# A change to a kernel

A Trainium2 kernel in Tile for eight cores. Each change is traced through the code before it is run; then its result is given, and at the end why.

## The inputs

From the reference program:

~~~python
kernel_name = 'mk_audio_tower_d1_tok_audfeat512_r4_81dd2d'
~~~

The reference program's inputs, by name, type and shape, before any split over the cores:

~~~text
x: bfloat16 [32, 125, 24]
L0_tok_W: bfloat16 [128, 120]
L0_tok_b: bfloat16 [128]
L0_tok_gamma: bfloat16 [128]
L0_tok_beta: bfloat16 [128]
L0_attn_Wq: bfloat16 [128, 128]
L0_attn_bq: bfloat16 [128]
L0_attn_Wk: bfloat16 [128, 128]
L0_attn_bk: bfloat16 [128]
L0_attn_Wv: bfloat16 [128, 128]
L0_attn_bv: bfloat16 [128]
L0_attn_Wo: bfloat16 [128, 128]
L0_attn_bo: bfloat16 [128]
L0_ffn_gate_w: bfloat16 [16, 128]
L0_ffn_re_w1: bfloat16 [16, 128, 512]
L0_ffn_re_b1: bfloat16 [16, 512]
L0_ffn_re_w2: bfloat16 [16, 512, 128]
L0_ffn_re_b2: bfloat16 [16, 128]
L0_ffn_se_w1: bfloat16 [2, 128, 512]
L0_ffn_se_b1: bfloat16 [2, 512]
L0_ffn_se_w2: bfloat16 [2, 512, 128]
L0_ffn_se_b2: bfloat16 [2, 128]
~~~

## The kernel

This version passes the check below.

~~~python
import contextlib
import ml_dtypes
import numpy as np
import concourse.bass as bass
import concourse.tile as tile
from concourse import mybir
from concourse.masks import make_identity
BF = mybir.dt.bfloat16
F32 = mybir.dt.float32
ACTF = mybir.ActivationFunctionType
OP = mybir.AluOpType
AX = mybir.AxisListType
T, NB, NT, H, F, E, SH = 121, 4, 484, 128, 512, 16, 2
PN = 2 * T
NE = E + SH
ALL8 = [list(range(8))]
def input_shard_spec():
    return {"x": (("core_a", "core_b", "hbm"), None, None)}
def _consts():
    p = np.arange(128)
    ident = np.eye(128, dtype=np.float32)
    cols = np.zeros((128, 8), np.float32)
    cols[:, 0] = (p // 16) % 2 == 0
    cols[:, 1] = (p // 16) % 2 == 1
    cols[:, 2] = -(p % 32 == 16).astype(np.float32)
    cols[:, 3] = -(p % 32 == 0).astype(np.float32)
    cols[:, 4] = p == 127
    cols[:, 5] = -0.5 * (p != 127)
    a = np.concatenate([cols, 2 * ident], 1).astype(ml_dtypes.bfloat16)
    blk = (p[:, None] // 16 == p[None, :] // 16).astype(np.float32)
    cen = ident - 1.0 / 128
    cen0 = cen.copy()
    cen0[:, 127] = 0.0
    mean = np.full((128, 128), 1.0 / 128, np.float32)
    b = np.concatenate([blk, cen, cen0, mean], 1).astype(ml_dtypes.bfloat16)
    return a, b
def kernel(tc, ins, outs):
    nc = tc.nc
    V, S, G, PE = nc.vector, nc.scalar, nc.gpsimd, nc.tensor
    out = outs[0]
    ca_np, cb_np = _consts()
    ca_d = nc.inline_tensor(ca_np, name="ca_tab")
    cb_d = nc.inline_tensor(cb_np, name="cb_tab")
    ET = mybir.EngineType
    with contextlib.ExitStack() as st:
        st.enter_context(tc.manual_schedule(engines={ET.PE, ET.Activation, ET.DVE, ET.SP, ET.Pool}))
        cp = st.enter_context(tc.sbuf_pool(name="const", bufs=1))
        wp = st.enter_context(tc.sbuf_pool(name="weights", bufs=1))
        idt = cp.tile([128, 128], BF, name="idt")
        make_identity(nc, idt[:])
        idb = idt[:]
        fr = cp.tile([T, NB, 120], BF, name="fr")
        def ldx(i):
            nc.sync.dma_start(out=fr[:, 2 * i : 2 * i + 2, :], in_=bass.AP(ins["x"][:, :, :].tensor, 6000 * i, [[24, T], [3000, 2], [1, 120]]))
        ldx(0)
        wc = cp.tile([128, 120], BF, name="wc")
        nc.scalar.dma_start(out=wc[:], in_=ins["L0_tok_W"][:, :])
        ldx(1)
        ca = cp.tile([128, 136], BF, name="ca")
        idb2 = ca[:, 8:136]
        vecs = cp.tile([128, 8], BF, name="vecs")
        def ldvec(eng, i, k):
            eng.dma_start(out=vecs[:, i : i + 1], in_=ins[k][:].rearrange("(p o) -> p o", o=1))
        ldvec(nc.scalar, 0, "L0_tok_b")
        S.preload_act_table_set("natural_log_exp_and_others")
        for i, k in enumerate(("L0_tok_gamma", "L0_tok_beta", "L0_attn_bq", "L0_attn_bk", "L0_attn_bv", "L0_attn_bo")):
            ldvec(G, i + 1, k)
        cb = cp.tile([128, 512], BF, name="cb")
        nc.sync.dma_start(out=cb[:], in_=cb_d[:, :])
        blk, cen, cen0, onem = (cb[:, 128 * i : 128 * i + 128] for i in range(4))
        wa = cp.tile([128, 4, 128], BF, name="wa")
        for i, k in enumerate("qkvo"):
            nc.sync.dma_start(out=wa[:, i, :], in_=ins["L0_attn_W" + k][:, :])
        nc.sync.dma_start(out=ca[:], in_=ca_d[:, :])
        gw = cp.tile([16, 128], BF, name="gw")
        nc.sync.dma_start(out=gw[:], in_=ins["L0_ffn_gate_w"][:, :])
        w1 = wp.tile([128, NE, F], BF, name="w1")
        w1b = wp.tile([127, NE, F], BF, name="w1b")
        w1p = wp.tile([128, NE, F], BF, name="w1p")
        w2 = wp.tile([128, NE, 4, H], BF, name="w2")
        groups = [("se", 0, 2, 0), ("re", 0, 4, 2), ("re", 4, 8, 6), ("re", 8, 12, 10), ("re", 12, 16, 14)]
        b2 = cp.tile([128, 128], BF, name="b2")
        V.memset(b2[:], 0.0)
        def load_group(pre, lo, hi, s):
            n = hi - lo
            s1 = ins[f"L0_ffn_{pre}_w1"][lo:hi]
            nc.sync.dma_start(out=w1[:, s : s + n, :], in_=s1.rearrange("e p f -> p e f"))
            nc.sync.dma_start(
                out=w1b[:, s : s + n, :],
                in_=bass.AP(s1.tensor, lo * H * F + 127 * F, [[0, 127], [H * F, n], [1, F]]),
            )
            nc.sync.dma_start(out=w1p[127:128, s : s + n, :], in_=ins[f"L0_ffn_{pre}_b1"][lo:hi, :].rearrange("(o e) f -> o e f", o=1))
            nc.sync.dma_start(
                out=w2[:, s : s + n, :, :],
                in_=ins[f"L0_ffn_{pre}_w2"][lo:hi].rearrange("e (p c) h -> p e c h", c=4),
            )
        eps = cp.tile([128, 2], F32, name="eps")
        V.memset(eps[:, 0:1], 1e-5)
        V.memset(eps[:, 1:2], 1e-6)
        nhalf = cp.tile([128, 1], F32, name="nhalf")
        V.memset(nhalf[:], -0.5)
        eps5, eps6 = eps[:, 0:1], eps[:, 1:2]
        PT = cp.tile([128, NB, 8, 128], BF, name="PT")
        V.memset(PT[:, :, :, T:128], 0.0)
        NM = cp.tile([T, NB, 256], BF, name="NM")
        V.memset(NM[:], 0.0)
        vaug = cp.tile([T, NB, 8, 17], BF, name="vaug")
        V.memset(vaug[:], 1.0)
        gbuf = [cp.tile([128, 4, 256], BF, name=f"gb{i}") for i in range(3)]
        for g in gbuf:
            V.memset(g[:, :, PN:256], 0.0)
        p2 = st.enter_context(tc.psum_pool(name="psL2", bufs=2))
        pa = st.enter_context(tc.psum_pool(name="psA", bufs=1))
        pz = st.enter_context(tc.psum_pool(name="psZ", bufs=1))
        ps = contextlib.ExitStack()
        pb = ps.enter_context(tc.psum_pool(name="psB", bufs=2))
        pc = ps.enter_context(tc.psum_pool(name="psC", bufs=2))
        def mm(o, l, r, start=True, stop=True):
            PE.matmul(o, l, r, start=start, stop=stop)
        acc0 = pz.tile([128, 4, 128], F32, tag="z", name="acc0")
        def warm(n, w=512):
            for _ in range(n):
                mm(acc0[:].rearrange("p j h -> p (j h)")[:, 0:w], idb, cb[:, 0:w])
        hv = [slice(PN * i, PN * i + PN) for i in range(2)]
        h = cp.tile([128, NT], F32, name="h")
        st6 = cp.tile([128, 2, 6], F32, name="st6")
        fT = cp.tile([120, NB, T], BF, name="fT")
        wcT = cp.tile([120, 128], BF, name="wcT")
        vf = cp.tile([128, 8], F32, name="vf")
        cf = cp.tile([128, 8], F32, name="cf")
        idf = cp.tile([128, 128], F32, name="idf")
        me, mo, ce, co, e127, lsc = (cf[:, i : i + 1] for i in range(6))
        cg_, cbe_, bq_, bk_, _, bo_ = (vf[:, i : i + 1] for i in range(1, 7))
        fps = [pb.tile([128, 2, 128], BF, tag="s", name="fps") for q in range(2)]
        wps = pc.tile([128, 128], BF, tag="n", name="wps")
        for b in range(2):
            PE.transpose(fps[0][0:120, b, 0:T], fr[:, b, :], idb[0:T, 0:T])
        PE.transpose(wps[0:120, :], wc[:], idb)
        for b in range(2):
            PE.transpose(fps[1][0:120, b, 0:T], fr[:, 2 + b, :], idb[0:T, 0:T])
        V.tensor_copy(fT[:, 0:2, :], fps[0][0:120, :, 0:T])
        V.tensor_copy(wcT[:], wps[0:120, :])
        V.tensor_copy(vf[:, 0:1], vecs[:, 0:1])
        V.tensor_copy(fT[:, 2:4, :], fps[1][0:120, :, 0:T])
        V.tensor_copy(idf[:], idb)
        for q in range(2):
            hps = p2.tile([128, PN], F32, tag="l2", name="hps")
            mm(hps[:], wcT[:], fT[:, 2 * q : 2 * q + 2, :].rearrange("p b t -> p (b t)"))
            S.activation(h[:, hv[q]], hps[:], ACTF.Relu, bias=vf[:, 0:1])
            V.bn_stats(st6[:, q, :], h[:, hv[q]])
        V.tensor_copy(w1[0:1, 0, 0:1], st6[0:1, 1, 0:1])
        stall = cp.tile([128, 8, 12], F32, name="stall")
        with tc.collective(replica_groups=ALL8, shared_outs=[stall[:]], sems=1) as cc:
            (recv,) = cc.sems
            inc = cc.remote_dma_broadcast_einops(stall[:], st6[:].rearrange("p q s -> p (q s)"), remote_sem=recv, repeat="R p f -> S p R f")
            cc.wait_inc(recv, inc, acquire=[stall[:]])
        for g in groups:
            load_group(*g)
        nc.sync.dma_start(out=b2[0:16, :], in_=ins["L0_ffn_re_b2"][:, :])
        nc.sync.dma_start(out=b2[16:18, :], in_=ins["L0_ffn_se_b2"][:, :])
        wT = cp.tile([128, 4, 128], BF, name="wT")
        wTps = pc.tile([128, 4, 128], BF, tag="n", name="wTps")
        for i in range(4):
            PE.transpose(wTps[:, i, :], wa[:, i, :], idb)
        S.activation(wT[:], wTps[:], ACTF.Copy)
        warm(2)
        gwf = cp.tile([16, 128], F32, name="gwf")
        gm = cp.tile([16, 2], F32, name="gm")
        ceng = cp.tile([128, 128], BF, name="ceng")
        cgl = cp.tile([128, 160], BF, name="cgl")
        gwh, gwl = cgl[:, 128:144], cgl[:, 144:160]
        V.tensor_copy(vf[:, 1:3], vecs[:, 1:3])
        V.tensor_scalar(ceng[:], cen, cg_, None, OP.mult)
        V.tensor_copy(cgl[:, 0:128], cen)
        V.tensor_reduce(gm[:, 0:1], gw[:], AX.X, OP.add)
        V.tensor_scalar(gm[:, 1:2], gm[:, 0:1], 1.0 / 128, None, OP.mult)
        V.tensor_scalar(gwf[:], gw[:], gm[:, 1:2], None, OP.subtract)
        bops = pb.tile([128, 2], F32, tag="s", name="bops")
        mm(bops[:, 0:1], wT[:, 3, :], vecs[:, 5:6])
        mm(bops[:, 1:2], cen, vecs[:, 2:3])
        warm(2, 256)
        gps = pb.tile([128, 16], F32, tag="s", name="gps")
        PE.transpose(gps[:], gwf[:], idf[0:16, 0:16])
        warm(3)
        bop = cp.tile([128, 2], F32, name="bop")
        V.tensor_copy(bop[:, 1:2], bops[:, 1:2])
        mv = cp.tile([128, 2], F32, name="mv")
        V.bn_aggr(mv[:], stall[:].rearrange("p r s -> p (r s)"))
        AB = cp.tile([128, 8], F32, name="AB")
        V.tensor_scalar(AB[:, 2:3], mv[:, 1:2], 1e-5, None, OP.add)
        G.tensor_tensor(AB[:, 3:4], AB[:, 2:3], nhalf[:], OP.pow)
        yb = cp.tile([128, NT], BF, name="yb")
        aT = cp.tile([128, NT], BF, name="aT")
        for p in range(2):
            if p == 0:
                V.tensor_copy(gwh, gps[:])
                V.tensor_tensor(gwl, gps[:], gwh, OP.subtract)
            V.tensor_scalar(yb[:, hv[p]], h[:, hv[p]], mv[:, 0:1], AB[:, 3:4], OP.subtract, OP.mult)
        def norm(srcs, nm, row127, lhs, bias):
            ycs, sqs, y0s, vps, lvs, rss = [], [], [], [], [], []
            for i, src in enumerate(srcs):
                yc = pb.tile([128, PN], F32, tag="s", name="yc")
                mm(yc[:], lhs, src)
                ycs.append(yc)
            for i, src in enumerate(srcs):
                sq = cp.tile([128, PN], BF, name=f"sq{nm}{i}")
                S.activation(sq[:], ycs[i][:], ACTF.Square, **bias)
                sqs.append(sq)
                if row127:
                    y0 = pb.tile([128, PN], F32, tag="s", name="y0")
                    mm(y0[:], cen0, src)
                    y0s.append(y0)
                else:
                    y0s.append(ycs[i])
            warm(1, 256)
            for i in range(len(srcs)):
                vp = pc.tile([128, PN], F32, tag="n", name="vp")
                mm(vp[:], onem, sqs[i][:])
                lv = cp.tile([128, PN], F32, name=f"lv{nm}{i}")
                rs = cp.tile([128, PN], F32, name=f"rs{nm}{i}")
                S.activation(lv[:], vp[:], ACTF.Ln, bias=eps5)
                S.activation(rs[:], lv[:], ACTF.Exp, scale=lsc if row127 else -0.5)
                rss.append(rs)
            return y0s, rss
        y0s, rss = norm([yb[:, hv[p]] for p in range(2)], "a", False, ceng[:], dict(bias=bop[:, 1:2]))
        warm(4)
        V.tensor_copy(vf[:, 3:7], vecs[:, 3:7])
        V.tensor_tensor(bop[:, 0:1], bops[:, 0:1], bo_, OP.add)
        V.tensor_tensor(AB[:, 0:1], AB[:, 3:4], cg_, OP.mult)
        V.scalar_tensor_tensor(AB[:, 1:2], mv[:, 0:1], AB[:, 0:1], cbe_, OP.mult, OP.subtract)
        V.tensor_tensor(AB[:, 4:5], bop[:, 0:1], AB[:, 1:2], OP.subtract)
        V.tensor_copy(cf[:], ca[:, 0:8])
        zz = cp.tile([128, 128], BF, name="zz")
        V.memset(zz[:], 0.0)
        W18 = cp.tile([T, 4, 128], BF, name="W18")
        V.memset(W18[:], 0.0)
        V.memset(W18[:, :, 16:18], 0.5)
        xk = cp.tile([T, 2, 128], BF, name="xk")
        V.memset(xk[:], 1.0)
        wTs = cp.tile([128, 4, 128], BF, name="wTs")
        V.memset(wTs[:], 0.0)
        res = [cp.tile([128, n, H], BF, name=f"res{i}") for i, n in enumerate((2, 1, 1))]
        for r_ in res:
            V.memset(r_[:], 0.0)
        def ln1(p):
            V.scalar_tensor_tensor(aT[:, hv[p]], y0s[p][:], bop[:, 1:2], rss[p][:], OP.add, OP.mult)
        yres = cp.tile([128, NT], F32, name="yres")
        kT = cp.tile([128, NT], BF, name="kT")
        qT = cp.tile([128, NT], BF, name="qT")
        ks = cp.tile([128, NT], F32, name="ks")
        kr = cp.tile([128, NT], BF, name="kr")
        qh = cp.tile([128, NT], BF, name="qh")
        km = [cp.tile([128, NT], BF, name=f"km{i}") for i in range(2)]
        qm = [cp.tile([128, NT], BF, name=f"qm{i}") for i in range(2)]
        qa = [cp.tile([128, NT], BF, name=f"qa{i}") for i in range(2)]
        otok = cp.tile([T, NB, 128], BF, name="otok")
        orec = cp.tile([T, NB, 8], F32, name="orec")
        oT = cp.tile([128, NT], BF, name="oT")
        h2 = cp.tile([128, NT], F32, name="h2")
        h2b = cp.tile([128, NT], BF, name="h2b")
        h2l = cp.tile([128, NT], BF, name="h2l")
        xT = cp.tile([128, NT], BF, name="xT")
        kqs = [None, None]
        def kq_mm(p):
            kps = p2.tile([128, PN], F32, tag="l2", name="kps")
            mm(kps[:], wT[:, 1, :], aT[:, hv[p]])
            qps = pb.tile([128, PN], F32, tag="s", name="qps")
            mm(qps[:], wT[:, 0, :], aT[:, hv[p]])
            kqs[p] = (kps, qps)
        def k_relu(p):
            V.tensor_scalar(kT[:, hv[p]], kqs[p][0][:], bk_, 0.0, OP.add, OP.max)
        def ksum(p):
            ksps = pc.tile([128, PN], F32, tag="n", name="ksps")
            mm(ksps[:], blk, kT[:, hv[p]])
            S.activation(qT[:, hv[p]], kqs[p][1][:], ACTF.Relu, bias=bq_)
            S.activation(ks[:, hv[p]], ksps[:], ACTF.Ln, bias=eps6)
            S.activation(kr[:, hv[p]], ks[:, hv[p]], ACTF.Exp, scale=-1.0)
        def km_make(p):
            for i, (m, cc_) in enumerate(((me, ce), (mo, co))):
                V.tensor_scalar(km[i][:, hv[p]], kT[:, hv[p]], m, cc_, OP.mult, OP.add)
        def qm_make(p):
            V.tensor_tensor(qh[:, hv[p]], qT[:, hv[p]], kr[:, hv[p]], OP.mult)
            for i, m in enumerate((me, mo)):
                V.tensor_scalar(qm[i][:, hv[p]], qh[:, hv[p]], m, None, OP.mult)
        ln1(0)
        kq_mm(0)
        k_relu(0)
        ksum(0)
        ln1(1)
        kq_mm(1)
        k_relu(1)
        ksum(1)
        vps = []
        for p in range(2):
            vps.append(p2.tile([128, 2, 128], F32, tag="l2", name="vps"))
            for b in range(2):
                mm(vps[p][0:T, b, :], aT[:, (2 * p + b) * T : (2 * p + b + 1) * T], wT[:, 2, :])
        qm_make(0)
        km_make(0)
        for p in range(2):
            S.activation(vaug[:, 2 * p : 2 * p + 2, :, 0:16], vps[p][0:T, :, :].rearrange("p b (h d) -> p b h d", d=16), ACTF.Copy)
        S.activation(yres[:], h[:], ACTF.Identity, bias=AB[:, 4:5], scale=AB[:, 0:1])
        def scores_mm(p, g):
            sp = (pc if g % 2 else pb).tile([128, 2, 2, 128], F32, tag="n" if g % 2 else "s", name="sp")
            r = slice(32 * g, 32 * g + 32)
            for par in range(2):
                for b in range(2):
                    c = slice((2 * p + b) * T, (2 * p + b + 1) * T)
                    PE.matmul(sp[0:T, b, par, 0:T], qm[par][r, c], kT[r, c], start=True, stop=True, tile_position=(32 * g, 0))
            return sp
        def scores_max(p, g, sp):
            V.tensor_reduce(NM[:, 2 * p : 2 * p + 2, 32 * g + 16 : 32 * g + 129 : 112], sp[0:T, :, :, 0:T], AX.X, OP.max)
        def scores(p, g):
            scores_max(p, g, scores_mm(p, g))
        nmp = [None, None]
        def tmax(p):
            nmp[p] = nmps = pa.tile([128, 2, 2, 128], BF, tag="m", name="nmps")
            for par in range(2):
                for b in range(2):
                    PE.transpose(nmps[:, par, b, 0:T], NM[:, 2 * p + b, par * 128 : par * 128 + 128], idb[0:T, 0:T])
        def addmax(p):
            nmps = nmp[p]
            for par in range(2):
                V.tensor_tensor(
                    qa[par][:, hv[p]].rearrange("p (b t) -> p b t", b=2),
                    nmps[:, par, :, 0:T],
                    qm[par][:, hv[p]].rearrange("p (b t) -> p b t", b=2),
                    OP.add,
                )
        def probs(p, g):
            probs_exp(p, g, probs_mm(p, g))
        def probs_mm(p, g):
            sp = (pa if g == 2 else p2).tile([128, 2, 2, 128], F32, tag="m" if g == 2 else "l2", name="sp2")
            r = slice(32 * g, 32 * g + 32)
            for par in range(2):
                for b in range(2):
                    c = slice((2 * p + b) * T, (2 * p + b + 1) * T)
                    PE.matmul(sp[0:T, b, par, 0:T], km[par][r, c], qa[par][r, c], start=True, stop=True, tile_position=(32 * g, 0))
            return sp
        def probs_exp(p, g, sp):
            S.activation(PT[0:T, 2 * p : 2 * p + 2, 2 * g : 2 * g + 2, 0:T], sp[0:T, :, :, 0:T], ACTF.Exp)
        ops = [None, None]
        def pv(p, g):
            if g == 0:
                ops[p] = (pa if p else pc).tile([128, 2, 8, 17], F32, tag="m" if p else "n", name="ops")
            for hh in (2 * g, 2 * g + 1):
                for b in range(2):
                    mm(ops[p][:, b, hh, :], PT[0:T, 2 * p + b, hh, :], vaug[:, 2 * p + b, hh, :])
        def ao1(p):
            bs = slice(2 * p, 2 * p + 2)
            V.reciprocal(orec[:, bs, :], ops[p][0:T, :, :, 16])
            V.tensor_tensor(
                otok[:, bs, :].rearrange("p b (h d) -> p b h d", d=16),
                ops[p][0:T, :, :, 0:16],
                orec[:, bs, :].unsqueeze(3).to_broadcast([T, 2, 8, 16]),
                OP.mult,
            )
        def ao2a(p):
            otps = (pa if p else pc).tile([128, 2, 128], BF, tag="m" if p else "n", name="otps")
            for b in range(2):
                PE.transpose(otps[:, b, 0:T], otok[:, 2 * p + b, :], idb[0:T, 0:T])
            return otps
        def ao2b(p, otps):
            V.tensor_copy(oT[:, hv[p]].rearrange("c (b t) -> c b t", b=2), otps[:, :, 0:T])
        def ao2(p):
            ao2b(p, ao2a(p))
        wop = [None, None]
        def wop_mm(p):
            wop[p] = (pa if p else pc).tile([128, PN], F32, tag="m" if p else "n", name="wops")
            mm(wop[p][:], wT[:, 3, :], oT[:, hv[p]])
        def h2b_add(p):
            V.tensor_tensor(h2b[:, hv[p]], wop[p][:], yres[:, hv[p]], OP.add)
        def ao3(p):
            wop_mm(p)
            h2b_add(p)
        def h2f1(i, p=1):
            if i == 0:
                V.tensor_tensor(h2[:, hv[p]], wop[p][:], yres[:, hv[p]], OP.add)
            else:
                V.tensor_tensor(h2l[:, hv[p]], h2[:, hv[p]], h2b[:, hv[p]], OP.subtract)
        def h2f(p):
            h2f1(0, p)
            h2f1(1, p)
        def jv(t, p):
            return t[:, hv[p]].rearrange("c (j q) -> c j q" if p else "c (q j) -> c j q", j=2)
        ln = [None, None]
        def ln2b(p):
            y0, rs = ln[p]
            V.scalar_tensor_tensor(
                xT[:, hv[p]].rearrange("c (j q) -> c q j", j=2),
                y0[:].rearrange("c (q j) -> c q j", j=2),
                e127,
                rs[:].rearrange("c (q j) -> c q j", j=2),
                OP.add,
                OP.mult,
            )
        wg = cp.tile([T, 4, 16], F32, name="wg")
        gt = [{n: cp.tile([T, 2, 16], F32, name=f"{n}{p}") for n in ("z", "msk", "th", "den", "ex")} for p in range(2)]
        for p in range(2):
            gt[p]["t8"] = cp.tile([T, 2, 8], F32, name=f"t8{p}")
            gt[p]["sm"] = cp.tile([T, 2], F32, name=f"sm{p}")
            gt[p]["vs"] = cp.tile([T, 4], F32, name=f"vs{p}")
        lgps = [None, None]
        def logits(p):
            lgps[p] = (pa if p else p2).tile([T, 2, 16], F32, tag="m" if p else "l2", name="lgp")
            for j in range(2):
                hb, hl = jv(h2b, p)[:, j, :], jv(h2l, p)[:, j, :]
                mm(lgps[p][:, j, :], hb, gwh, True, False)
                mm(lgps[p][:, j, :], hl, gwh, False, False)
                mm(lgps[p][:, j, :], hb, gwl, False, True)
        def var_tok(p, sq):
            vt = (pa if p else p2).tile([T, 2], F32, tag="m" if p else "l2", name="vt")
            for j in range(2):
                mm(vt[:, j : j + 1], sq[:].rearrange("c (q j) -> c j q", j=2)[:, j, :], onem[:, 0:1])
            return vt
        def bc(ap):
            return ap.to_broadcast([T, 2, 16])
        def gate(p):
            d = gt[p]
            z, msk, th, den, ex, t8, sm, vs = (d[n][:] for n in ("z", "msk", "th", "den", "ex", "t8", "sm", "vs"))
            def mx(j):
                V.max(t8[:, j, :], lgps[p][:, j, :])
            return dict(
                m0=lambda: mx(0),
                m1=lambda: mx(1),
                z1=lambda: V.tensor_tensor(z, lgps[p][:], bc(t8[:, :, 0:1]), OP.subtract),
                msk=lambda: V.tensor_tensor(msk, lgps[p][:], bc(t8[:, :, 3:4]), OP.is_ge),
                zr=lambda: V.tensor_tensor(z, z, bc(vs[:, 2:4].unsqueeze(2)), OP.mult),
                th=lambda: S.activation(th, z, ACTF.Tanh, scale=0.5),
                den=lambda: V.tensor_scalar(den, th, -1.0, 1.0, OP.mult, OP.add),
                rec=lambda: V.reciprocal(den, den),
                ex=lambda: V.scalar_tensor_tensor(ex, th, 1.0, den, OP.add, OP.mult),
                exm=lambda: V.tensor_tensor(ex, ex, msk, OP.mult),
                sm=lambda: V.tensor_reduce(sm, ex, AX.X, OP.add),
                smr=lambda: V.reciprocal(sm, sm),
                z2=lambda: V.scalar_tensor_tensor(z, ex, -1.0, bc(sm.unsqueeze(2)), OP.add, OP.mult),
                wg=lambda: V.tensor_tensor(wg[:, 2 * p : 2 * p + 2, :], ex, bc(sm.unsqueeze(2)), OP.mult),
                w18=lambda: V.tensor_copy(W18[:, 2 * p : 2 * p + 2, 0:16], wg[:, 2 * p : 2 * p + 2, :]),
            )
        g0, g1 = gate(0), gate(1)
        def run(g, names):
            for n in names.split():
                g[n]()
        def zero(p):
            mm(acc0[:, 2 * p : 2 * p + 2, :], zz[:], cb[:, 0:256], True, False)
        def racc(p):
            for j in range(2):
                for t in (h2b, h2l):
                    mm(acc0[0:T, 2 * p + j, :], jv(t, p)[:, j, :], idb2, False, False)
        for g in range(4):
            scores(0, g)
        yrt = cp.tile([T, 2, 128], F32, name="yrt")
        yps = pa.tile([128, 2, 128], F32, tag="m", name="yps")
        for j in range(2):
            PE.transpose(yps[0:T, j, :], jv(yres, 1)[:, j, :], idf[:])
        S.activation(yrt[:], yps[0:T, :, :], ACTF.Copy)
        tmax(0)
        qm_make(1)
        sc = [scores_mm(1, g) for g in range(2)]
        addmax(0)
        scores_max(1, 0, sc[0])
        probs(0, 0)
        scores_max(1, 1, sc[1])
        probs(0, 1)
        probs(0, 2)
        scores(1, 2)
        sc3 = scores_mm(1, 3)
        probs(0, 3)
        scores_max(1, 3, sc3)
        km_make(1)
        for g in range(4):
            pv(0, g)
        ao1(0)
        tmax(1)
        addmax(1)
        otps0 = ao2a(0)
        probs(1, 0)
        ao2b(0, otps0)
        probs(1, 1)
        ao3(0)
        probs(1, 2)
        yc = pb.tile([128, PN], F32, tag="s", name="yc")
        mm(yc[:], cen, h2b[:, hv[0]])
        sp13 = probs_mm(1, 3)
        sq = cp.tile([128, PN], BF, name="sqb0")
        S.activation(sq[:], yc[:], ACTF.Square)
        probs_exp(1, 3, sp13)
        h2f(0)
        vp = pc.tile([128, PN], F32, tag="n", name="vp")
        mm(vp[:], onem, sq[:])
        y0 = pb.tile([128, PN], F32, tag="s", name="y0")
        mm(y0[:], cen0, h2b[:, hv[0]])
        lv = cp.tile([128, PN], F32, name="lvb0")
        rs0 = cp.tile([128, PN], F32, name="rsb0")
        S.activation(lv[:], vp[:], ACTF.Ln, bias=eps5)
        S.activation(rs0[:], lv[:], ACTF.Exp, scale=lsc)
        vt0 = var_tok(0, sq)
        S.activation(gt[0]["vs"][:, 0:2], vt0[:], ACTF.Ln, bias=eps5[0:T, :])
        S.activation(gt[0]["vs"][:, 2:4], gt[0]["vs"][:, 0:2], ACTF.Exp, scale=-0.5)
        logits(0)
        warm(2, 128)
        zero(0)
        racc(0)
        ln[0] = [y0, rs0]
        S.preload_act_table_set("gelu_and_others")
        ln2b(0)
        run(g0, "m0 m1 z1 zr msk")
        g0["th"]()
        for s in range(NE):
            G.tensor_tensor(w1p[0:127, s, :], w1[0:127, s, :], w1b[:, s, :], OP.subtract)
        ps.close()
        p1 = st.enter_context(tc.psum_pool(name="psL1", bufs=2))
        def gate3(p):
            w18ps = pa.tile([128, 2, 128], BF, tag="m", name="w18ps")
            for j in range(2):
                PE.transpose(w18ps[:, j, 0:T], W18[:, 2 * p + j, :], idb[0:T, 0:T])
            V.tensor_copy(wTs[:, 2 * p : 2 * p + 2, 0:T], w18ps[:, :, 0:T])
        acc = [cp.tile([T, 2, 128], F32, name=f"acc{p}") for p in range(2)]
        W = 2
        allr = [cp.tile([128, 8, 2 * H], BF, name="allr0")[:]] + [cp.tile([128 // W, 8, W * H], BF, name=f"allr{i}")[:] for i in (1, 2)]
        ov = out[:, :, :].rearrange("a t h -> (a t h)").rearrange("(r q f) -> q r f", r=8, q=2)
        LAST = 3
        units = [(s, 0, (0, 1)) for s in range(NE)] + [(s, 1, (0, 1)) for s in range(NE - LAST)]
        units += [(s, 1, (j,)) for j in range(2) for s in range(NE - LAST, NE)]
        def l1(u, between=None):
            s, p, js = units[u]
            n = T * len(js)
            c0 = PN * p + T * js[0]
            w1v = w1p[:, s, :].rearrange("k (p c) -> k c p", c=4)
            lp = p1.tile([128, 4, 256], F32, tag="l1", name="lp")
            for c in range(4):
                mm(lp[:, c, 0:n], w1v[:, c, :], xT[:, c0 : c0 + n])
                if between and c == 1:
                    between()
            S.activation(gbuf[u % 3][:, :, 0:n], lp[:, :, 0:n], ACTF.Gelu)
        def l2(u, o, first, last):
            s, p, js = units[u]
            gb = gbuf[u % 3]
            for i in range(len(js)):
                for c in range(4):
                    mm(o[:, i, :], gb[:, c, i * T : i * T + 128], w2[:, s, c, :], first and c == 0, last and c == 3 and (first or i == 1))
        ccs = []
        def finish(i):
            if i == 0:
                ccs.append(st.enter_context(tc.collective(replica_groups=ALL8, shared_outs=allr, sems=3)))
            cc = ccs[0]
            inc = cc.remote_dma_broadcast_einops(
                allr[i],
                res[i][:].rearrange("p j h -> p (j h)"),
                remote_sem=cc.sems[i],
                repeat="R (a w) f -> S a R (w f)" if i else "R p f -> S p R f",
                sizes=dict(w=W) if i else None,
            )
            cc.wait_inc(cc.sems[i], inc, acquire=[allr[i]])
            if i == 0:
                nc.sync.dma_start(out=ov[0].rearrange("r (p f) -> p r f", p=T), in_=allr[0][0:T, :, :])
            else:
                g = T // W
                o = ov[1][:, (i - 1) * T * H : i * T * H]
                nc.sync.dma_start(out=o[:, 0 : g * W * H].rearrange("r (a f) -> a r f", a=g), in_=allr[i][0:g, :, :])
                (nc.sync if i == 1 else nc.scalar).dma_start(out=o[:, g * W * H :].unsqueeze(0), in_=allr[i][g : g + 1, :, 0:H])
        def b2add(p):
            ob = pa.tile([128, 2, 128], F32, tag="m", name="ob")
            for j in range(2):
                mm(ob[:, j, :], wTs[:, 2 * p + j, :], b2[:], True, True)
            V.tensor_tensor(acc[p][:], ob[0:T, :, :], acc[p][:], OP.add)
        sqt = cp.tile([T, 2, 128], BF, name="sqt")
        lg1 = cp.tile([T, 2, 16], F32, name="lg1")
        pair1 = {}
        def p1_wo():
            for j in range(2):
                mm(acc0[0:T, 2 + j, :], jv(oT, 1)[:, j, :], wT[:, 3, :])
        def p1_res():
            V.tensor_tensor(acc[1][:], acc0[0:T, 2:4, :], yrt[:], OP.add)
        def p1_y():
            pair1["y"] = y = pa.tile([T, 2, 160], F32, tag="m", name="y1")
            for j in range(2):
                mm(y[:, j, :], jv(h2b, 1)[:, j, :], cgl[:], True, False)
                mm(y[:, j, 144:160], jv(h2l, 1)[:, j, :], gwh, False, True)
            vs = gt[1]["vs"]
            for j in range(2):
                S.activation(sqt[:, j, :], y[:, j, 0:128], ACTF.Square, scale=128.0**-0.5, accum_out=vs[:, j : j + 1])
            V.tensor_copy(lg1[:], y[:, :, 128:144])
            V.tensor_tensor(lg1[:], y[:, :, 144:160], lg1[:], OP.add)
            lgps[1] = lg1
            run(g1, "m0 m1")
        def p1_var():
            vs = gt[1]["vs"]
            V.tensor_scalar(vs[:, 0:2], vs[:, 0:2], 1e-5, None, OP.add)
            G.tensor_tensor(vs[:, 2:4], vs[:, 0:2], nhalf[0:T, :].to_broadcast([T, 2]), OP.pow)
        def p1_x():
            rst = gt[1]["vs"][:, 2:4]
            V.tensor_tensor(xk[:, :, 0:127], pair1["y"][:, :, 0:127], rst.unsqueeze(2).to_broadcast([T, 2, 127]), OP.mult)
        def p1_xt():
            xps = pa.tile([128, 2, 128], BF, tag="m", name="xps")
            for j in range(2):
                PE.transpose(xps[:, j, 0:T], xk[:, j, :], idb[0:T, 0:T])
            V.tensor_copy(xT[:, hv[1]].rearrange("c (j q) -> c j q", j=2), xps[:, :, 0:T])
        def gate0_end():
            otps1 = ao2a(1)
            run(g0, "ex exm")
            ao2b(1, otps1)
            run(g0, "sm smr wg")
        r1 = lambda names: lambda: run(g1, names)
        wops1 = lambda: wop_mm(1)
        steps = {
            1: lambda: run(g0, "den rec"),
            2: gate0_end,
            6: lambda: (wops1(), h2b_add(1)),
            7: lambda: (p1_wo(), h2f1(0), h2f1(1)),
            8: p1_res,
            9: p1_y,
            10: lambda: (p1_var(), run(g1, "z1 msk"), g0["w18"]()),
            11: p1_x,
            12: r1("zr"),
            13: lambda: (p1_xt(), run(g1, "den rec")),
            14: r1("ex sm"),
            15: lambda: (gate3(0), run(g1, "smr z2")),
            16: r1("den rec"),
            17: lambda: b2add(0),
            18: r1("ex exm"),
            19: r1("sm smr wg"),
            21: r1("w18"),
            23: lambda: gate3(1),
            25: lambda: b2add(1),
        }
        tanh_after = {2: g0, 14: g1, 17: g1}
        def l1x(u, step):
            if u < len(units):
                l1(u, step)
                if u in tanh_after:
                    tanh_after[u]["th"]()
        l1(0)
        l1(1)
        for g in range(4):
            pv(1, g)
        run(g0, "den rec ex sm smr z2")
        ao1(1)
        for u, (s, p, js) in enumerate(units):
            l1x(u + 2, steps.get(u))
            if s < 2 and p == 0:
                l2(u, acc0[:, 0:2, :], False, s == 1)
                if s == 1:
                    V.tensor_scalar(acc[0][:], acc0[0:T, 0:2, :], 0.5, None, OP.mult)
            else:
                o = (pa if u == 4 else p2).tile([128, 2, 128], F32, tag="m" if u == 4 else "l2", name="o")
                l2(u, o, True, True)
                for i, j in enumerate(js):
                    if s < NE - 1:
                        dst = acc[p][:, j, :]
                    else:
                        dst = res[0][0:T, j, :] if p == 0 else res[1 + j][0:T, 0, :]
                    w = 0.5 if s < 2 else wg[:, 2 * p + j, s - 2 : s - 1]
                    V.scalar_tensor_tensor(dst, o[0:T, i, :], w, acc[p][:, j, :], OP.mult, OP.add)
                if s == NE - 1:
                    finish(0 if p == 0 else 1 + js[0])
~~~

## The check

Each version is built for the chip and then run in the instruction-level simulator with its race detector on. The run must end, and the outputs must be finite and agree with the reference within bounds. A version can fail by a data race, a semaphore race, a deadlock, NaN or inf, wrong values, a read of memory that it has not written, or a refusal by the build. The simulator fills memory that was never written with NaN and refuses most reads of bytes that still belong to an earlier tile. Tile gives a tile its slot at its first write; tiles of one tag take their slots in the order in which the code first writes them, while other ready work may be reordered; a deadlock over slots is found when the kernel is built. The race detector takes semaphore waits and drains, with what follows from them, as order. Queue order serves between TensorE's matmuls and transposes, except in the row-tile case below; on another engine it does not order a compute instruction's write after an earlier compute instruction's read, whatever the distance. It also counts as data races, when nothing orders them, two engines on one PSUM bank and 32-partition quadrant, reads included; two matmuls from different row tiles of one tiling mode into one bank and quadrant; and two Pool instructions in which different Q7 cores both read or both write the same 16 partitions, the cores being counted from each operand's start partition. A wait on an engine's compute instruction covers its earlier compute instructions. Most reads of SBUF or PSUM bytes last written under another tensor's name are refused, padding included.

## Change 1, to the kernel above

~~~diff
--- before.py
+++ after.py
@@ -106,9 +106,10 @@
         V.memset(NM[:], 0.0)
         vaug = cp.tile([T, NB, 8, 17], BF, name="vaug")
         V.memset(vaug[:], 1.0)
-        gbuf = [cp.tile([128, 4, 256], BF, name=f"gb{i}") for i in range(3)]
+        gbuf = [cp.tile([128, 4, 256], BF, name=f"gb{i}") for i in range(4)]
         for g in gbuf:
             V.memset(g[:, :, PN:256], 0.0)
+        V.memset(gbuf[3][:, :, T:128], 0.0)
         p2 = st.enter_context(tc.psum_pool(name="psL2", bufs=2))
         pa = st.enter_context(tc.psum_pool(name="psA", bufs=1))
         pz = st.enter_context(tc.psum_pool(name="psZ", bufs=1))
@@ -181,14 +182,15 @@
         warm(2, 256)
         gps = pb.tile([128, 16], F32, tag="s", name="gps")
         PE.transpose(gps[:], gwf[:], idf[0:16, 0:16])
-        warm(3)
+        warm(2)
+        warm(1, 160)
         bop = cp.tile([128, 2], F32, name="bop")
         V.tensor_copy(bop[:, 1:2], bops[:, 1:2])
         mv = cp.tile([128, 2], F32, name="mv")
         V.bn_aggr(mv[:], stall[:].rearrange("p r s -> p (r s)"))
         AB = cp.tile([128, 8], F32, name="AB")
-        V.tensor_scalar(AB[:, 2:3], mv[:, 1:2], 1e-5, None, OP.add)
-        G.tensor_tensor(AB[:, 3:4], AB[:, 2:3], nhalf[:], OP.pow)
+        S.activation(AB[:, 2:3], mv[:, 1:2], ACTF.Ln, bias=eps5)
+        S.activation(AB[:, 3:4], AB[:, 2:3], ACTF.Exp, scale=-0.5)
         yb = cp.tile([128, NT], BF, name="yb")
         aT = cp.tile([128, NT], BF, name="aT")
         for p in range(2):
@@ -230,6 +232,9 @@
         V.scalar_tensor_tensor(AB[:, 1:2], mv[:, 0:1], AB[:, 0:1], cbe_, OP.mult, OP.subtract)
         V.tensor_tensor(AB[:, 4:5], bop[:, 0:1], AB[:, 1:2], OP.subtract)
         V.tensor_copy(cf[:], ca[:, 0:8])
+        bqm = cp.tile([128, 2], F32, name="bqm")
+        V.tensor_tensor(bqm[:, 0:1], bq_, me, OP.mult)
+        V.tensor_tensor(bqm[:, 1:2], bq_, mo, OP.mult)
         zz = cp.tile([128, 128], BF, name="zz")
         V.memset(zz[:], 0.0)
         W18 = cp.tile([T, 4, 128], BF, name="W18")
@@ -246,10 +251,9 @@
             V.scalar_tensor_tensor(aT[:, hv[p]], y0s[p][:], bop[:, 1:2], rss[p][:], OP.add, OP.mult)
         yres = cp.tile([128, NT], F32, name="yres")
         kT = cp.tile([128, NT], BF, name="kT")
-        qT = cp.tile([128, NT], BF, name="qT")
+        qT = [cp.tile([128, NT], BF, name=f"qT{i}") for i in range(2)]
         ks = cp.tile([128, NT], F32, name="ks")
         kr = cp.tile([128, NT], BF, name="kr")
-        qh = cp.tile([128, NT], BF, name="qh")
         km = [cp.tile([128, NT], BF, name=f"km{i}") for i in range(2)]
         qm = [cp.tile([128, NT], BF, name=f"qm{i}") for i in range(2)]
         qa = [cp.tile([128, NT], BF, name=f"qa{i}") for i in range(2)]
@@ -272,22 +276,23 @@
         def ksum(p):
             ksps = pc.tile([128, PN], F32, tag="n", name="ksps")
             mm(ksps[:], blk, kT[:, hv[p]])
-            S.activation(qT[:, hv[p]], kqs[p][1][:], ACTF.Relu, bias=bq_)
+            for i, m in enumerate((me, mo)):
+                S.activation(qT[i][:, hv[p]], kqs[p][1][:], ACTF.Relu, bias=bqm[:, i : i + 1], scale=m)
             S.activation(ks[:, hv[p]], ksps[:], ACTF.Ln, bias=eps6)
             S.activation(kr[:, hv[p]], ks[:, hv[p]], ACTF.Exp, scale=-1.0)
         def km_make(p):
             for i, (m, cc_) in enumerate(((me, ce), (mo, co))):
                 V.tensor_scalar(km[i][:, hv[p]], kT[:, hv[p]], m, cc_, OP.mult, OP.add)
         def qm_make(p):
-            V.tensor_tensor(qh[:, hv[p]], qT[:, hv[p]], kr[:, hv[p]], OP.mult)
-            for i, m in enumerate((me, mo)):
-                V.tensor_scalar(qm[i][:, hv[p]], qh[:, hv[p]], m, None, OP.mult)
+            for i in range(2):
+                V.tensor_tensor(qm[i][:, hv[p]], qT[i][:, hv[p]], kr[:, hv[p]], OP.mult)
         ln1(0)
         kq_mm(0)
         k_relu(0)
         ksum(0)
         ln1(1)
         kq_mm(1)
+        km_make(0)
         k_relu(1)
         ksum(1)
         vps = []
@@ -296,7 +301,6 @@
             for b in range(2):
                 mm(vps[p][0:T, b, :], aT[:, (2 * p + b) * T : (2 * p + b + 1) * T], wT[:, 2, :])
         qm_make(0)
-        km_make(0)
         for p in range(2):
             S.activation(vaug[:, 2 * p : 2 * p + 2, :, 0:16], vps[p][0:T, :, :].rearrange("p b (h d) -> p b h d", d=16), ACTF.Copy)
         S.activation(yres[:], h[:], ACTF.Identity, bias=AB[:, 4:5], scale=AB[:, 0:1])
@@ -476,8 +480,9 @@
         otps0 = ao2a(0)
         probs(1, 0)
         ao2b(0, otps0)
+        wop_mm(0)
         probs(1, 1)
-        ao3(0)
+        h2b_add(0)
         probs(1, 2)
         yc = pb.tile([128, PN], F32, tag="s", name="yc")
         mm(yc[:], cen, h2b[:, hv[0]])
@@ -522,20 +527,26 @@
         LAST = 3
         units = [(s, 0, (0, 1)) for s in range(NE)] + [(s, 1, (0, 1)) for s in range(NE - LAST)]
         units += [(s, 1, (j,)) for j in range(2) for s in range(NE - LAST, NE)]
+        U1 = 2 * NE - LAST
+        def gslot(u):
+            return u % 3 if u < U1 + 2 else 3 if u == U1 + 2 else (u - 1) % 3
         def l1(u, between=None):
             s, p, js = units[u]
             n = T * len(js)
             c0 = PN * p + T * js[0]
             w1v = w1p[:, s, :].rearrange("k (p c) -> k c p", c=4)
-            lp = p1.tile([128, 4, 256], F32, tag="l1", name="lp")
+            if u == U1 + 2:
+                lp = pa.tile([128, 4, 128], F32, tag="m", name="lps")
+            else:
+                lp = p1.tile([128, 4, 256], F32, tag="l1", name="lp")
             for c in range(4):
                 mm(lp[:, c, 0:n], w1v[:, c, :], xT[:, c0 : c0 + n])
                 if between and c == 1:
                     between()
-            S.activation(gbuf[u % 3][:, :, 0:n], lp[:, :, 0:n], ACTF.Gelu)
+            S.activation(gbuf[gslot(u)][:, :, 0:n], lp[:, :, 0:n], ACTF.Gelu)
         def l2(u, o, first, last):
             s, p, js = units[u]
-            gb = gbuf[u % 3]
+            gb = gbuf[gslot(u)]
             for i in range(len(js)):
                 for c in range(4):
                     mm(o[:, i, :], gb[:, c, i * T : i * T + 128], w2[:, s, c, :], first and c == 0, last and c == 3 and (first or i == 1))
@@ -637,7 +648,9 @@
         run(g0, "den rec ex sm smr z2")
         ao1(1)
         for u, (s, p, js) in enumerate(units):
-            l1x(u + 2, steps.get(u))
+            l1x(u + (2 if u < U1 else 3), steps.get(u))
+            if u == U1 - 1:
+                l1x(u + 3, None)
             if s < 2 and p == 0:
                 l2(u, acc0[:, 0:2, :], False, s == 1)
                 if s == 1:
~~~

### Trace

1. Hunks in order.
- (a) `gbuf` grows from 3 to 4 tiles, and `gbuf[3][:, :, T:128]` is zeroed.
- (b) `warm(3)` becomes `warm(2)` plus `warm(1, 160)`. `AB[:, 2:4]` now comes from ScalarE Ln/Exp instead of VectorE add and Pool pow.
- (c) New `bqm` [128, 2] F32.
- (d) `qT` becomes two tiles and `qh` goes.
- (e) `ksum` makes two masked Relus. `qm_make` becomes two products. `km_make(0)` moves ahead of `k_relu(1)`.
- (f) `wop_mm(0)` moves ahead of `probs(1, 1)`; `h2b_add(0)` stays after it.
- (g) `U1`, `gslot`; unit U1+2 takes its PSUM from `pa` tag "m".
- (h) The main loop runs `l1` one unit further ahead from u = 32.

2. Space. One gbuf is 4·256·2 = 2048 bytes per partition. The second `qT` replaces `qh` at 968 bytes each, and `bqm` is tiny. The weights take 4·18432 = 73728 bytes and the largest remaining items are a few KiB each (`PT` 8192, `allr` 3·4096), so about 2 KiB more is far from the limit. PSUM: psL2 2 banks, psA 1, psZ 1, psL1 2·4096 bytes = 4 banks, total 8 as before. The new `lps` is 4·128·4 = 2048 bytes, exactly the one bank tag "m" already needs for `sp2` [128,2,2,128] F32. Closed.

3. Hunk b. `warm(1, 160)` reads `cb[:, 0:160]`, loaded by DMA, and writes `acc0` columns 0 to 159, which nobody reads before `zero(0)`. `zero(0)` starts with `start=True` on the whole first half. The flags of the later accumulations are untouched.

4. Is the Ln/Exp pair equal to the old value? Old: (var + 1e-5)^-0.5. New: Ln(var + eps5), then Exp(-0.5·x), the same function. `eps5` is `eps[:, 0:1]`, memset to 1e-5 on VectorE before. The table set `natural_log_exp_and_others` was preloaded and holds both, as the Trainium skill's ScalarE page lists. That page measures Exp at up to 165 ULP, harmless next to bf16 `yb`. `AB[:, 2:3]` has no other reader; `AB[:, 3:4]` feeds `yb` and `AB[:, 0:1]`, still under the same name. `nhalf` remains written for `p1_var`.

5. Could the ScalarE queue block? Before the Ln it holds the `wT` copy; after it come the norm Squares, which need `yb`, which needs `AB[:, 3:4]`. `mv` comes from `bn_aggr` on `stall`, whose arrival depends on `st6`, produced earlier. No cycle. The removed Pool pow took its waits with it; the next Pool compute is `G.tensor_tensor(w1p[0:127, s, :], ...)`, whose inputs `w1` and `w1b` come from DMAs that Tile waits on directly. All its operands start at partition 0, so cores line up. Nothing used the pow as a barrier in the printed lines.

6. Hunk c. `bq_` is `vf[:, 3:4]`, written by `V.tensor_copy(vf[:, 3:7], vecs[:, 3:7])` before. `me`, `mo` are `cf` columns 0 and 1, and `V.tensor_copy(cf[:], ca[:, 0:8])` stands on the line directly above. Both inputs are F32 SBUF starting at partition 0, one quadrant. The same-engine read after write is a tile dependency with a semaphore from Tile. Closed by that line order.

7. Hunks d, e. Relu(m·x + m·bq) with m in {0, 1} gives m·Relu(x + bq). The old path rounded qT to bf16, multiplied by `kr`, rounded, then masked; the new masks first, giving the same bits up to the sign of zero. Scale and bias are [128, 1] F32 pointers in SBUF, legal per the skill page on ScalarE. `qps` is wholly written by its matmul, so 0·x cannot be NaN from unwritten data. Both halves `hv[0]`, `hv[1]` of each `qT[i]` are written by `ksum(0)`, `ksum(1)` before `qm_make(0)`, `qm_make(1)`. No leftover reader of `qT[:, ...]` as one tile or of `qh` appears.

8. `km_make(0)` reads `kT[:, hv[0]]` after `k_relu(0)` and `cf` after its copy; it only delays `k_relu(1)` on VectorE. Does any tile get held in a loop? `kqs[1]` slots are waiting on `k_relu(1)` and `ksum(1)`, and `km_make(0)` waits on neither. Closed.

9. Hunk f, tag "n" with two slots. First writes in order: sp(0,1), sp(0,3), sc[1], sc3, ops[0], otps0, wops, vp. Moving `wop_mm(0)` leaves this order unchanged, because `probs(1, 1)` uses tag "l2". wops needs the slot of ops[0], freed by `ao1(0)`, and needs `oT`, from `ao2b(0)` on the line above. The matmuls of `probs(1, 1)` behind it need `qa`, ready after `addmax(1)`. `ao2b(0)` itself waits only on `otps0` transposes, issued ahead. `vp` needs the slot of otps0, freed by `ao2b`. `h2b_add(0)` still precedes the centring matmul on `h2b`. No cycle.

10. Hunk g, units. NE = 18, LAST = 3: p = 0 is u 0..17; p = 1 pairs are 18..32; singles j = 0 are 33, 34, 35; j = 1 are 36, 37, 38. U1 = 33, so unit 35 is (17, 1, (0,)), n = 121. `gslot`: 32→2, 33→0, 34→1, 35→3, 36→2, 37→0, 38→1.

11. Is each `l1` issued once? Pre-loop 0 and 1; u = 0..32 issues 2..34; u = 32 also issues 35; u = 33, 34, 35 issue 36, 37, 38; u = 36 asks 39, stopped by `if u < len(units)`. Every unit once. `steps` ends at 25 and `tanh_after` at 17, so no callback is lost.

12. Does a Gelu overwrite a buffer whose `l2` comes later? `l1(34)` writes slot 1, last read by `l2(31)`. `l1(35)` writes slot 3, fresh. `l1(36)` at u = 33 writes slot 2 after `l2(32)` at u = 32. `l1(37)` at u = 34 writes slot 0 after `l2(33)`. `l1(38)` at u = 35 writes slot 1 after `l2(34)`. `l2(35)` reads slot 3 at u = 35. Reader precedes writer in program order each time, so Tile adds the wait.

13. Unwritten bytes in slot 3? `l2(35)` has `len(js)` = 1, so it reads only columns 0:128. Gelu writes 0:121; `V.memset(gbuf[3][:, :, T:128], 0.0)` writes 121:128. Columns 128:242 stay unwritten but are never read. The other slots keep finite older columns at 121:128, which only reach output rows 121 to 127, beyond the `0:T` readers. Closed by the memset.

14. `lps` in tag "m", one slot. Its predecessor is `ob` of `b2add(1)` at u = 25, released by the VectorE add into `acc[1]`, long before u = 32. No tag "m" tile follows. `lps` is written on [128, 4, 0:121] and read on exactly that by Gelu. Gelu(34) needs a psL1 slot freed by Gelu(32), issued at u = 30. `l1(36)` then reuses the slot of unit 33, whose Gelu was issued at u = 31. No cycle and no bank shared, since `lps` owns its bank.

15. Ends: `finish(1)` fires at u = 35 and `finish(2)` at u = 38 as before; semaphores and `res` are untouched.

16. Weighing: no fault was found. The riskiest new access is the `l2(35)` read of `gbuf[3]` columns 121:128, closed by the added memset; next is the slot rotation, closed by step 12. The forecast is that the check is passed.

Verdict before the run: it passes the check (chance of passing: 93 in 100).

### Result

The version passed the check.

## Why change 1 passed

A near version read memory that it had not written, or went out of bounds:

~~~text
concourse.bass_interp.WorkerFailure: Worker process crashed during simulation: 1 (exit code 1), 2 (exit code 1), 3 (exit code 1), 4 (exit code 1), 5 (exit code 1), 6 (exit code 1), 7 (exit code 1), 8 (exit code 1)
Worker 1 raised RuntimeError: Attempt to read data for sbuf tensor gb3_152 (id: 27) accessed memory that's partially uninitialized
(The other workers' errors are in this exception's `raised`, and on stderr.)
~~~

From that version to this one:

~~~diff
--- before.py
+++ after.py
@@ -110,4 +110,5 @@
         for g in gbuf:
             V.memset(g[:, :, PN:256], 0.0)
+        V.memset(gbuf[3][:, :, T:128], 0.0)
         p2 = st.enter_context(tc.psum_pool(name="psL2", bufs=2))
         pa = st.enter_context(tc.psum_pool(name="psA", bufs=1))
~~~

The deciding point is the new fourth buffer. Unit 35 is (17, 1, (0,)), so its Gelu writes `gbuf[3][:, :, 0:n]` with n = 121. Its `l2` loads `gb[:, c, i * T : i * T + 128]` with i = 0, columns 0 to 127. Columns 121 to 127 of this slot have only one writer, `V.memset(gbuf[3][:, :, T:128], 0.0)`; the loop memset covers `PN:256`, columns 242 to 255.

The near version differs by that memset alone. Its message names `gb3_152` as "partially uninitialized", which fits this read; the message names no instruction, but `gslot` gives slot 3 to unit 35 alone, so `l2(35)` is the only reader of that tile in the code. The deciding rule, that unwritten SBUF may as a rule not be read, comes from the check and the message.

In the old kernel the units with one `j` (121 columns) used slots 0 to 2, where earlier 242-column Gelus had already filled columns 121 to 127. Unit 35 alone uses slot 3, so nothing wide ever ran there.

The rotation also holds: `gslot` gives 2, 0, 1 to units 36, 37, 38, and each Gelu is written after the `l2` of units 32, 33, 34. `lps` takes 2048 bytes, the one bank of tag "m", whose last tile was `ob` at u = 25.

The trace in hindsight. The forecast was right. Step 13 decided it: Gelu fills columns 0 to 120, the read takes 0 to 127, and the added memset supplies 121 to 127. The near version, without that line, confirms that reading. The recount of steps 10 to 12 and 14 gives U1 = 33, slots 2, 0, 1, 3, 2, 0, 1 for units 32 to 38, every unit issued once, and `lps` in one 2048-byte bank. The pass agrees with step 9 on the order of tag "n" and with step 14 on the psL1 reuse; it is a simulator run and says nothing of a run on the chip.

To carry over. When a rotation gains a buffer that only narrow units use, compare the columns its producer writes with those its consumer loads, since wide earlier units no longer fill the rest.
